# A change to a kernel

A Trainium2 kernel in Tile. Each change is traced through the code before it is run; then its result is given, and at the end why.

## The inputs

The reference program's inputs, by name, type and shape:

~~~text
x: float32 [3327, 1024]
adj: float32 [3327, 3327]
L0_gnn_adj_scaling_factor: float32 []
L0_gnn_weight: float32 [1024, 1024]
L0_gnn_wgt_alpha: float32 []
L0_gnn_act_alpha: float32 []
L0_gnn_act_alpha2: float32 []
L1_gnn_W: float32 [8, 1024, 64]
L1_gnn_a1: float32 [8, 64]
L1_gnn_a2: float32 [8, 64]
L1_gnn_W1: float32 [256, 512]
L1_gnn_b1: float32 [256]
L1_gnn_W2: float32 [256, 256]
L1_gnn_b2: float32 [256]
L1_gnn_W3: float32 [512, 256]
L1_gnn_b3: float32 [512]
L1_gnn_W4: float32 [1024, 512]
L1_gnn_b4: float32 [1024]
~~~

## The kernel

This version passes the check below.

~~~python
from contextlib import ExitStack
import concourse.bass as bass
import concourse.tile as tile
from concourse import mybir
from concourse._compat import with_exitstack
from concourse.masks import make_identity
F32 = mybir.dt.float32
BF16 = mybir.dt.bfloat16
F32R = mybir.dt.float32r
U8 = mybir.dt.uint8
I8 = mybir.dt.int8
AF = mybir.ActivationFunctionType
ALU = mybir.AluOpType
AX = mybir.AxisListType
PSUM = bass.MemoryType.PSUM
DRAM = bass.MemoryType.DRAM
P = 128
N = 3327
T = (N + P - 1) // P
NP = T * P
TH = T // 2
F = 1024
KF = F // P
FC = F // 512
NH = 8
HD = 64
EMB = NH * HD
HC = HD + 1
HW = 4 * HC
NPAIR = NH // 2
D1, D2, D3 = 256, 256, 512
EPS = 1e-5
SLOPE = 0.2
ROUND = 12582912.0
QA = 15.0
QW = 7.0
SUBS = [range(0, 7), range(7, 13), range(13, 20), range(20, 26)]
PARTS = SUBS
GT = 2
def rows_of(t):
    return min(P, N - t * P)
def row_pieces(t):
    n = rows_of(t)
    m = n - n % 16
    return [r for r in (slice(0, m), slice(m, n)) if r.stop > r.start]
@with_exitstack
def two_layer_kernel(
    ctx: ExitStack,
    tc: tile.TileContext,
    x: bass.AP,
    adj: bass.AP,
    adj_t: bass.AP,
    asf: bass.AP,
    w0: bass.AP,
    wgt_alpha: bass.AP,
    act_alpha: bass.AP,
    act_alpha2: bass.AP,
    w_heads: bass.AP,
    a1: bass.AP,
    a2: bass.AP,
    w1t: bass.AP,
    b1: bass.AP,
    w2t: bass.AP,
    b2: bass.AP,
    w3t: bass.AP,
    b3: bass.AP,
    w4t: bass.AP,
    b4: bass.AP,
    out: bass.AP,
):
    nc = tc.nc
    const = ctx.enter_context(tc.tile_pool(name="const", bufs=1))
    dram = ctx.enter_context(tc.tile_pool(name="dram", bufs=1, space=DRAM))
    small = ctx.enter_context(tc.tile_pool(name="small", bufs=4))
    ident = const.tile([P, P], F32, name="ident")
    make_identity(nc, ident)
    ident_b = const.tile([P, P], BF16, name="ident_b")
    nc.vector.tensor_copy(ident_b, ident)
    ones = const.tile([P, P], F32, name="ones")
    nc.gpsimd.memset(ones, 1.0)
    x1_d = dram.tile([NP, F], F32, name="x1_d")
    mask_d = dram.tile([T, P, T, P], U8, name="mask_d")
    feat_d = dram.tile([T, NH, P, HW], F32, name="feat_d")
    dsum_d = dram.tile([T, NPAIR, P, HW], F32, name="dsum_d")
    src_d = [dram.tile([NH, len(sub) * P], F32, name=f"src_d{i}") for i, sub in enumerate(SUBS)]
    enc_d = dram.tile([NP, EMB], F32, name="enc_d")
    const.tile([P, 120], F32, name="gap")
    ndst = const.tile([P, T, NH], F32, name="ndst")
    ratio = const.tile([P, T, NH], F32, name="ratio")
    def reciprocal(t, name):
        r = const.tile([P, 1], F32, name=name)
        nc.vector.reciprocal(r, t)
        return r
    def scaled(t, c, name):
        r = const.tile([P, 1], F32, name=name)
        nc.vector.tensor_scalar(r, t, c, None, ALU.mult)
        return r
    def load_rows(dst, ap, t):
        if rows_of(t) < P:
            nc.vector.memset(dst, 0.0)
        for r in row_pieces(t):
            nc.sync.dma_start(dst[r], ap[t * P + r.start : t * P + r.stop, :])
    def inverse_std(var, n, eps, tag):
        v, s, r, q = (small.tile([P, n], F32, tag=tag + c, name=tag + c) for c in "vsrq")
        nc.vector.tensor_scalar(v, var, eps, None, ALU.add)
        nc.scalar.activation(s, v, AF.Sqrt)
        nc.vector.reciprocal(r, s)
        nc.vector.tensor_tensor(q, v, r, ALU.mult)
        nc.vector.tensor_tensor(q, q, s, ALU.add)
        nc.vector.tensor_scalar(q, q, 0.5, None, ALU.mult)
        nc.vector.reciprocal(r, q)
        return r
    def statistics(stats, src, ordered=False):
        for c in range(FC):
            ins = nc.vector.bn_stats(stats[:, c, :], src[:, c * 512 : (c + 1) * 512])
            if ordered:
                tc.keep_in_program_order(ins)
    def normalised(dst, src):
        stats = small.tile([P, FC, 6], F32, tag="stats", name="stats")
        statistics(stats, src)
        mv = small.tile([P, 2], F32, tag="mv", name="mv")
        nc.vector.bn_aggr(mv, stats.rearrange("p c s -> p (c s)"))
        r = inverse_std(mv[:, 1:2], 1, EPS, "ln")
        nc.vector.tensor_scalar(dst, src, mv[:, 0:1], r, ALU.subtract, ALU.mult)
    def normaliser(mv, n, eps, factor, tag):
        rs = inverse_std(mv[:, :, 1], n, eps, tag)
        nc.vector.tensor_scalar(rs, rs, factor, None, ALU.mult)
        nb = small.tile([P, n], F32, tag=f"{tag}n", name=f"{tag}n")
        nc.vector.scalar_tensor_tensor(nb, mv[:, :, 0], -1.0, rs, ALU.mult, ALU.mult)
        return rs, nb
    def large(stack, name, shape, dtype=F32):
        pool = tc.tile_pool(name=name, bufs=1, side="right", reuse_waits="tile")
        return stack.enter_context(pool).tile(shape, dtype, name=name)
    with tc.tile_pool(name="wh", bufs=1, reuse_waits="tile") as whp, tc.tile_pool(
        name="at", bufs=2, reuse_waits="tile"
    ) as atp, tc.tile_pool(name="mm", bufs=2, space=PSUM) as mm_ps:
        def adjacency(t, js, mk):
            nj = len(js)
            r = slice(js[0], js[0] + nj)
            at = atp.tile([P, 7, P], F32, tag="at", name="at", bufs=3)[:, :nj]
            nc.sync.dma_start(at, adj_t[t][:, r, :])
            hi = atp.tile([P, 7, P], F32R, tag="hi", name="hi")[:, :nj]
            ins = nc.scalar.copy(hi, at)
            if t == 0:
                tc.keep_in_program_order(ins)
            lo = atp.tile([P, 7, P], F32R, tag="lo", name="lo")[:, :nj]
            nc.vector.tensor_tensor(lo, at, hi.bitcast(F32), ALU.subtract)
            nc.vector.tensor_scalar(mk[:, r], at, 0.0, None, ALU.is_gt)
            if js is PARTS[-1]:
                if t == T - 1:
                    nc.vector.memset(mk[:, :, rows_of(t) :], 1)
                nc.gpsimd.dma_start(mask_d[t], mk)
            return hi, lo
        def adjacencies():
            for t in range(T):
                mk = atp.tile([P, T, P], U8, tag="mk", name="mk")
                for js in PARTS:
                    yield adjacency(t, js, mk)
        columns = adjacencies()
        row = const.tile([1, 4], F32, name="row")
        for i, ap in enumerate((asf, wgt_alpha, act_alpha, act_alpha2)):
            nc.gpsimd.dma_start(row[:, i : i + 1], ap.rearrange("(o d) -> o d", o=1))
        every = const.tile([P, 4], F32, name="every")
        row_ps = mm_ps.tile([P, F], F32, tag="mm", name="row_ps")
        nc.tensor.matmul(row_ps[:, :4], ones[:1], row, start=True, stop=True)
        nc.vector.tensor_copy(every, row_ps[:, :4])
        asf_t, wa_t, aa_t, aa2_t = (every[:, i : i + 1] for i in range(4))
        r_asf = reciprocal(asf_t, "r_asf")
        r_wa = reciprocal(wa_t, "r_wa")
        r_aa = reciprocal(aa_t, "r_aa")
        r_aa2 = reciprocal(aa2_t, "r_aa2")
        act_delta = scaled(aa_t, 1.0 / QA, "act_delta")
        wgt_delta = scaled(wa_t, 1.0 / QW, "wgt_delta")
        sup_delta = scaled(aa2_t, 1.0 / QA, "sup_delta")
        to_q = scaled(r_aa, QA, "to_q")
        to_w = scaled(r_wa, QW, "to_w")
        to_s = const.tile([P, 1], F32, name="to_s")
        nc.vector.tensor_tensor(to_s, act_delta, wgt_delta, ALU.mult)
        nc.vector.tensor_scalar(to_s, to_s, r_aa2, QA, ALU.mult, ALU.mult)
        w_life = ExitStack()
        w = large(w_life, "w", [P, KF, F])
        with tc.tile_pool(name="s1", bufs=2, reuse_waits="tile") as s1, tc.tile_pool(
            name="s1_tp", bufs=2, space=PSUM, reuse_waits="tile"
        ) as tp_ps:
            w_int = s1.tile([P, KF, F], BF16, name="w_int", bufs=1)
            w_stats = s1.tile([P, KF, FC, 6], F32, name="w_stats", bufs=1)
            def average(col, tag):
                ps = mm_ps.tile([P, F], F32, tag="mm", name=f"{tag}p")
                nc.tensor.matmul(ps[:, 0:1], ones, col, start=True, stop=True)
                r = small.tile([P, 1], F32, name=tag)
                nc.vector.tensor_scalar(r, ps[:, 0:1], 1.0 / P, None, ALU.mult)
                return r
            ready = {}
            def fetch(t0):
                xs = s1.tile([P, GT, F], F32, name="xs")
                mv = s1.tile([P, GT, 2], F32, name="mv")
                for q, t in enumerate(range(t0, t0 + GT)):
                    load_rows(xs[:, q], x, t)
                return xs, mv
            def measure(group, q, ordered=False):
                xs, mv = group
                stats = s1.tile([P, FC, 6], F32, name="stats1")
                statistics(stats, xs[:, q], ordered)
                nc.vector.bn_aggr(mv[:, q], stats.rearrange("p c s -> p (c s)"))
            def normalise(group, t0):
                xs, mv = group
                rs, nb = normaliser(mv, GT, EPS, to_q, "l0")
                for q in range(GT):
                    ready[t0 + q] = xs[:, q], rs[:, q : q + 1], nb[:, q : q + 1]
            def load(t0):
                group = fetch(t0)
                for q in range(GT):
                    measure(group, q)
                normalise(group, t0)
            def quantise(t):
                xs, rs, nb = ready.pop(t)
                xb = s1.tile([P, F], U8, name="xb")
                nc.scalar.activation(xb, xs, AF.Relu, bias=nb, scale=rs)
                xq = s1.tile([P, F], BF16, name="xq")
                nc.vector.tensor_scalar(xq, xb, QA, None, ALU.min)
                return xq
            def transposed(xq):
                tp = tp_ps.tile([P, KF, P], BF16, name="tp")
                for k in range(KF):
                    nc.tensor.transpose(tp[:, k, :], xq[:, k * P : (k + 1) * P], ident_b)
                xqt = s1.tile([P, KF, P], BF16, name="xqt")
                nc.scalar.copy(xqt, tp)
                return xqt
            load(0)
            for k in range(KF):
                nc.sync.dma_start(w[:, k, :], w0[k * P : (k + 1) * P, :])
            xqs = {t: quantise(t) for t in range(GT)}
            xqts = {t: transposed(xqs.pop(t)) for t in range(GT)}
            for k in range(KF):
                statistics(w_stats[:, k], w[:, k, :])
            w_mv = small.tile([P, 2], F32, name="w_mv")
            nc.vector.bn_aggr(w_mv, w_stats.rearrange("p k c s -> p (k c s)"))
            mean = average(w_mv[:, 0:1], "w_mean")
            dev = small.tile([P, 1], F32, name="w_dev")
            nc.vector.tensor_scalar(dev, w_mv[:, 0:1], mean, None, ALU.subtract)
            nc.vector.scalar_tensor_tensor(dev, dev, dev, w_mv[:, 1:2], ALU.mult, ALU.add)
            var = average(dev, "w_var")
            whole = small.tile([P, 1, 2], F32, name="whole")
            nc.vector.tensor_copy(whole[:, :, 0], mean)
            nc.vector.tensor_scalar(whole[:, :, 1], var, F * F / (F * F - 1.0), None, ALU.mult)
            w_rs, w_nb = normaliser(whole, 1, 0.0, to_w, "w")
            group = fetch(GT)
            for c in range(FC):
                r = slice(c * 512, (c + 1) * 512)
                for k in range(KF):
                    if c == 1 and k % 4 == 2:
                        measure(group, k // 4, ordered=True)
                    wb = s1.tile([P, F], I8, tag="sb", name="wb")[:, :512]
                    if k % 4 == 3:
                        nc.vector.tensor_scalar(wb, w[:, k, r], mean, w_rs, ALU.subtract, ALU.mult)
                    else:
                        nc.scalar.activation(wb, w[:, k, r], AF.Identity, bias=w_nb, scale=w_rs)
                    nc.vector.tensor_scalar(w_int[:, k, r], wb, QW, -QW, ALU.min, ALU.max)
            normalise(group, GT)
            w_life.close()
            supp = ExitStack()
            s_int = [large(supp, f"s_int{t}", [P, F], F32R) for t in reversed(range(T))][::-1]
            whead = whp.tile([P, KF, EMB], F32, name="whead")
            a1_t = whp.tile([P, EMB], F32, name="a1_t")
            a2_t = whp.tile([P, EMB], F32, name="a2_t")
            def product(t, mm, c):
                for k in range(KF):
                    nc.tensor.matmul(
                        mm[:, c * 512 : (c + 1) * 512],
                        xqts[t][:, k, :],
                        w_int[:, k, c * 512 : (c + 1) * 512],
                        start=(k == 0),
                        stop=(k == KF - 1),
                    )
            mms = {t: mm_ps.tile([P, F], F32, tag="mm", name="mm") for t in range(GT)}
            for c in range(FC):
                for t in range(GT):
                    product(t, mms[t], c)
            for t in range(T):
                if t % GT == 0 and 0 < t < T - GT:
                    load(t + GT)
                if t == GT:
                    nc.sync.dma_start(whead, w_heads.rearrange("(k p) e -> p k e", p=P))
                    nc.sync.dma_start(a1_t, a1.partition_broadcast(P))
                    nc.sync.dma_start(a2_t, a2.partition_broadcast(P))
                if t == T - 2:
                    part = next(columns)
                if t + GT < T:
                    xqs[t + GT] = quantise(t + GT)
                if GT <= t + 1 < T:
                    xqts[t + 1] = transposed(xqs.pop(t + 1))
                if t < GT:
                    mm = mms[t]
                else:
                    mm = mm_ps.tile([P, F], F32, tag="mm", name="mm")
                    for c in range(FC):
                        product(t, mm, c)
                del xqts[t]
                sb = s1.tile([P, F], U8, tag="sb", name="sb")
                nc.scalar.activation(sb, mm, AF.Relu, scale=to_s)
                nc.vector.tensor_scalar(s_int[t], sb, QA, None, ALU.min)
        with tc.tile_pool(name="s2", bufs=2, reuse_waits="tile") as s2, tc.tile_pool(
            name="s2_tp", bufs=2, space=PSUM, reuse_waits="tile"
        ) as tp_ps, tc.tile_pool(name="s2_wh", bufs=2, space=PSUM, reuse_waits="tile") as wh_ps:
            def heads(t, h):
                ht = s2.tile([P, KF, P], F32, name="ht", bufs=1)
                for g in range(KF // 4):
                    tp = tp_ps.tile([P, 4, P], F32, tag="tp2", name="tp2")
                    for q in range(4):
                        k = 4 * g + q
                        nc.tensor.transpose(tp[:, q, :], h[:, k * P : (k + 1) * P], ident)
                    nc.scalar.activation(ht[:, 4 * g : 4 * g + 4, :], tp, AF.Relu)
                whm = wh_ps.tile([P, EMB], F32, name="whm")
                for k in range(KF):
                    nc.tensor.matmul(whm, ht[:, k, :], whead[:, k, :], start=(k == 0), stop=(k == KF - 1))
                wht = s2.tile([P, EMB], F32, name="wht", bufs=1)
                nc.scalar.copy(wht, whm)
                src = small.tile([P, NH], F32, name="src")
                dst = small.tile([P, NH], F32, name="dst")
                for a_t, e in ((a1_t, src), (a2_t, dst)):
                    prod = s2.tile([P, EMB], F32, name="prod", bufs=1)
                    nc.vector.tensor_tensor(prod, wht, a_t, ALU.mult)
                    nc.vector.tensor_reduce(
                        e, prod.rearrange("p (h d) -> p h d", d=HD), AX.X, ALU.add
                    )
                nc.vector.tensor_scalar(ndst[:, t], dst, -1.0, None, ALU.mult)
                nc.scalar.activation(ratio[:, t], src, AF.Exp, scale=1.0 - SLOPE)
                sp = tp_ps.tile([P, 4, P], F32, tag="tp2", name="sp")
                nc.tensor.transpose(sp[:NH, 0, :], src, ident)
                srct = s2.tile([NH, P], F32, name="srct")
                nc.scalar.copy(srct, sp[:NH, 0, :])
                for sub, d in zip(SUBS, src_d):
                    if t in sub:
                        nc.gpsimd.dma_start(d[:, (t - sub[0]) * P : (t - sub[0] + 1) * P], srct)
                ft = s2.tile([P, NH, 2, HC], F32, name="ft", bufs=1)
                wh3 = wht.rearrange("p (h d) -> p h d", d=HD)
                for q, slope in enumerate((1.0, SLOPE)):
                    nc.scalar.activation(ft[:, :, q, HD], dst, AF.Exp, scale=slope)
                    nc.vector.tensor_tensor(
                        ft[:, :, q, :HD], wh3, ft[:, :, q, HD:].to_broadcast([P, NH, HD]), ALU.mult
                    )
                fw = s2.tile([P, NH, 2, 2 * HC], F32R, name="fw", bufs=1)
                f2 = ft.rearrange("p h q c -> p h (q c)")
                nc.scalar.copy(fw[:, :, 0], f2)
                nc.vector.tensor_tensor(fw[:, :, 1], f2, fw[:, :, 0].bitcast(F32), ALU.subtract)
                dw = s2.tile([P, NPAIR, 2, 2, HC], F32R, name="dw", bufs=1)
                for q in range(2):
                    nc.scalar.copy(
                        dw[:, :, q],
                        fw[:, :, q, HC:].bitcast(F32).rearrange("p (g e) c -> p g e c", e=2),
                    )
                nc.gpsimd.dma_start(
                    feat_d[t].rearrange("h p c -> p h c"),
                    fw.bitcast(F32).rearrange("p h q c -> p h (q c)"),
                )
                nc.gpsimd.dma_start(
                    dsum_d[t].rearrange("g p c -> p g c"),
                    dw.bitcast(F32).rearrange("p g q e c -> p g (q e c)"),
                )
            before = None
            for t in range(T):
                xt = s2.tile([P, F], F32, name="xt2")
                load_rows(xt, x, t)
                mm = mm_ps.tile([P, F], F32, tag="mm", name="mm2")
                for js in PARTS:
                    hi, lo = part
                    part = next(columns, None)
                    for q, j in enumerate(js):
                        for which in (hi, lo):
                            for c in range(FC):
                                nc.tensor.matmul(
                                    mm[:, c * 512 : (c + 1) * 512],
                                    which[:, q, :],
                                    s_int[j][:, c * 512 : (c + 1) * 512],
                                    start=(j == 0 and which is hi),
                                    stop=(j == T - 1 and which is lo),
                                )
                y = s2.tile([P, F], F32, name="y")
                nc.scalar.activation(y, mm, AF.Copy, scale=r_asf)
                nc.vector.tensor_scalar(y, y, asf_t, sup_delta, ALU.mult, ALU.mult)
                nc.vector.tensor_tensor(xt, xt, y, ALU.add)
                nc.gpsimd.dma_start(x1_d[t * P : (t + 1) * P, :], xt)
                normalised(y, xt)
                if before is not None:
                    heads(*before)
                before = (t, y)
            heads(*before)
    supp.close()
    halves = [(SUBS[0], SUBS[1]), (SUBS[2], SUBS[3])]
    units = [(c, g) for c in range(2) for g in range(NPAIR)]
    attends = [(c, g, e, si) for c, g in units for e in range(2) for si in range(2)]
    STEPS = 4 * T
    EDGE = 13 * T
    START = T - 2
    FRONT = 4
    LATE = 2 * T + START
    wide = ctx.enter_context(ExitStack())
    xs = large(wide, "xs", [P, 7, 2, 2 * HC])
    masks = [None, large(wide, "mask1", [P, 6, T, P], U8)]
    early = ExitStack()
    dw = large(early, "dw", [P, T, HW], F32R)
    f_even = large(early, "f_even", [P, T, HW], F32R)
    masks[0] = large(early, "mask0", [P, 7, T, P], U8)
    with tc.tile_pool(name="f1", bufs=1, reuse_waits="tile") as f1p, tc.tile_pool(
        name="sel", bufs=4, reuse_waits="tile"
    ) as selp, tc.tile_pool(name="srow", bufs=2, reuse_waits="tile") as srowp, tc.tile_pool(name="mf", bufs=2, reuse_waits="tile") as mfp, tc.tile_pool(
        name="md", bufs=2, reuse_waits="tile"
    ) as mdp, tc.tile_pool(name="s3", bufs=1, reuse_waits="tile") as s3, tc.tile_pool(
        name="s3_acc", bufs=7, space=PSUM, reuse_waits="tile"
    ) as acc_ps, tc.tile_pool(name="s3_m", bufs=1, space=PSUM, reuse_waits="tile") as m_ps:
        f_odd = f1p.tile([P, T, HW], F32R, name="f_odd")
        def load_features(dst, ap, h, pieces):
            for js in pieces:
                r = slice(js[0], js[-1] + 1)
                nc.sync.dma_start(dst[:, r].bitcast(F32), ap[r, h].rearrange("t p c -> p t c"))
        def load_mask(si, sub):
            for b, t in enumerate(sub):
                nc.sync.dma_start(masks[si][:, b], mask_d[t])
        def load_src(i):
            c, g, e, si = attends[i]
            nb = len(halves[c][si])
            srow = srowp.tile([P, 7, P], F32, name="srow")
            nc.sync.dma_start(
                srow[:, :nb].rearrange("p b i -> p (b i)"),
                src_d[2 * c + si][2 * g + e].partition_broadcast(P),
            )
            return srow
        def all_edges():
            for u, (c, g) in enumerate(units):
                blocks = [t for sub in halves[c] for t in sub]
                resident = u == 0 or units[u - 1][0] == c
                md = mdp.tile([P, 13, 2 * HC], F32, tag="md", name="md")
                mds.append(md)
                def mask_of(i):
                    if resident:
                        return masks[0][:, i] if i < 7 else masks[1][:, i - 7]
                    mask = s3.tile([P, T, P], U8, tag="mask1", name="mask1", bufs=2)
                    nc.sync.dma_start(mask, mask_d[blocks[i]])
                    return mask
                upcoming = mask_of(0)
                for i in range(len(blocks)):
                    mask = upcoming
                    if i + 1 < len(blocks):
                        upcoming = mask_of(i + 1)
                    ps = m_ps.tile([P, 512], F32, tag="mps", name="mps")[:, :HW]
                    for j in range(T):
                        if j % TH == 0:
                            mf = mfp.tile([P, TH, P], F32R, tag="mf", name="mf")
                            nc.scalar.copy(mf, mask[:, j : j + TH, :])
                        nc.tensor.matmul(ps, mf[:, j % TH, :], dw[:, j, :], start=(j == 0), stop=(j == T - 1))
                        if j == T - 1:
                            if i in (0, 7):
                                part = mdp.tile([P, 7, 2, 2 * HC], F32, tag="part", name="part", bufs=1)
                            nc.scalar.copy(part[:, i % 7], ps.rearrange("p (q c) -> p q c", q=2))
                            if i in (6, 12):
                                r = slice(i - i % 7, i + 1)
                                n = i % 7 + 1
                                nc.vector.tensor_tensor(md[:, r], part[:, :n, 0], part[:, :n, 1], ALU.add)
                        yield
        def edge_steps(n):
            if n < START:
                return min(n, START)
            if n < LATE:
                return START + (EDGE - START) * (n - START) // (LATE - START)
            u, m = divmod(n - LATE, STEPS)
            if u == len(units) - 1:
                return EDGE * len(units)
            first = min(T, max(0, (m - 6) * 2))
            return EDGE * (u + 1) + first + (EDGE - T) * max(0, m - 19) // (STEPS - 19)
        mds = []
        late = None
        edges = all_edges()
        done = 0
        def close(h, sub, su, md):
            nb = len(sub)
            up, dn = su[:, :nb, 0], su[:, :nb, 1]
            for b, t in enumerate(sub):
                nc.scalar.activation(up[:, b], up[:, b], AF.Copy, scale=ratio[:, t, h : h + 1])
            nc.vector.tensor_tensor(dn, md, dn, ALU.subtract)
            nc.vector.tensor_tensor(up, up, dn, ALU.add)
            rs = small.tile([P, 7, 1], F32, tag="rs", name="rs")
            nc.vector.reciprocal(rs[:, :nb], up[:, :, HD:])
            ht = s3.tile([P, 7, HD], F32, tag="ht3", name="ht3", bufs=2)
            for b in range(nb):
                nc.scalar.activation(ht[:, b], up[:, b, :HD], AF.Copy, scale=rs[:, b])
            ex = s3.tile([P, 7, HD], F32, tag="ex", name="ex")
            nc.scalar.activation(ex[:, :nb], ht[:, :nb], AF.Relu, scale=-1.0)
            nc.scalar.activation(ex[:, :nb], ex[:, :nb], AF.Exp, scale=-1.0)
            nc.vector.scalar_tensor_tensor(ht[:, :nb], ex[:, :nb], -1.0, ht[:, :nb], ALU.add, ALU.max)
            nc.gpsimd.dma_start(
                enc_d[sub[0] * P : (sub[-1] + 1) * P, h * HD : (h + 1) * HD].rearrange(
                    "(b p) d -> p b d", p=P
                ),
                ht[:, :nb],
            )
        old, young = PARTS[:3], [range(20, 24), range(24, 25), range(25, 26)]
        load_mask(0, SUBS[0])
        srow = load_src(0)
        load_features(f_even, feat_d, 0, old)
        load_features(dw, dsum_d, 0, old)
        load_mask(1, SUBS[1])
        for js in young:
            load_features(f_even, feat_d, 0, [js])
            load_features(dw, dsum_d, 0, [js])
        load_features(f_odd, feat_d, 1, old + young)
        for i, (c, g, e, si) in enumerate(attends):
            if i == len(attends) - 1:
                early.close()
                mlp = ctx.enter_context(ExitStack())
                def nodes(name):
                    n = large(mlp, name, [P, T * HW])
                    return (
                        n[:, : 4 * EMB].rearrange("p (q e) -> p q e", q=4),
                        n[:, 4 * EMB : 4 * (EMB + F)].rearrange("p (q e) -> p q e", q=4),
                    )
                weights = large(mlp, "weights", [P, T * HW])
                enc_x1 = [nodes("nodes0")]
                rest = large(mlp, "rest", [P, 7 * NP // 4])
                bb4 = rest[:, :F]
                bb1, bb2, bb3 = (rest[:, F + 4 * q : F + 4 * q + 4] for q in range(3))
                h1_0 = rest[:, F + 16 : F + 16 + D1 // P * 512].rearrange("p (m c) -> p m c", c=512)
                enct0 = rest[:, 2 * F + 16 : 2 * F + 16 + EMB // P * 512].rearrange(
                    "p (k c) -> p k c", c=512
                )
                w_at = iter((0, EMB * D1 // P, (EMB * D1 + D1 * D2) // P, (EMB * D1 + D1 * D2 + D2 * D3) // P))
                def weight(ap, k, m):
                    at = next(w_at)
                    wt = weights[:, at : at + k * m].rearrange("p (k m) -> p k m", k=k)
                    nc.sync.dma_start(wt, ap.rearrange("(k p) m -> p k m", p=P))
                    return wt
                def load_nodes(i, t0):
                    enc, x1 = enc_x1[i]
                    for q, t in enumerate(range(t0, min(t0 + 4, T))):
                        nc.sync.dma_start(enc[:, q, :], enc_d[t * P : (t + 1) * P, :])
                    for q, t in enumerate(range(t0, min(t0 + 4, T))):
                        nc.sync.dma_start(x1[:, q, :], x1_d[t * P : (t + 1) * P, :])
                load_nodes(0, 0)
                w1 = weight(w1t, EMB // P, D1)
                with nc.allow_non_contiguous_dma(reason="biases of a few hundred elements"):
                    for bb, ap in ((bb1, b1), (bb2, b2), (bb3, b3)):
                        m = ap.shape[0] // P
                        nc.sync.dma_start(bb[:, :m], ap.rearrange("(m p) -> p m", p=P))
                w2, w3 = weight(w2t, D1 // P, D2), weight(w3t, D2 // P, D3)
                w4 = weight(w4t, D3 // P, F)
                nc.sync.dma_start(bb4, b4.partition_broadcast(P))
                def first_layer():
                    for k in range(EMB // P):
                        tp = m_ps.tile([P, 512], F32, tag="mps", name="tp0")
                        for q in range(4):
                            nc.tensor.transpose(
                                tp[:, q * P : (q + 1) * P],
                                enc_x1[0][0][:, q, k * P : (k + 1) * P],
                                ident,
                            )
                        nc.scalar.copy(enct0[:, k], tp)
                        yield
                    for m in range(D1 // P):
                        ps = m_ps.tile([P, 512], F32, tag="mps", name="h0_ps")
                        for k in range(EMB // P):
                            nc.tensor.matmul(
                                ps,
                                w1[:, k, m * P : (m + 1) * P],
                                enct0[:, k],
                                start=(k == 0),
                                stop=(k == EMB // P - 1),
                            )
                            if k == EMB // P - 1:
                                nc.scalar.activation(
                                    h1_0[:, m], ps, AF.Relu, bias=bb1[:, m : m + 1]
                                )
                            yield
                first_group = first_layer()
            h = 2 * g + e
            sub, mask = halves[c][si], masks[si]
            nb = len(sub)
            f = f_odd if e else f_even
            srow_next = load_src(i + 1) if i + 1 < len(attends) else None
            accs = [acc_ps.tile([P, HW], F32, tag="acc", name="acc") for _ in sub]
            for j in range(T):
                n = i * T + j
                k, m = divmod(n - 20, 2 * T)
                if m == 0 and 1 <= k < 2 * len(units) - 1:
                    ck, gk = units[(k + 1) // 2]
                    load_features(f_even if k % 2 else f_odd, feat_d, 2 * gk + (k + 1) % 2, [range(T)])
                u, m = divmod(n - LATE, STEPS)
                if m == 0 and 0 <= u < len(units) - 1:
                    load_features(dw, dsum_d, units[u + 1][1], PARTS)
                if n in (STEPS * NPAIR - T, STEPS * NPAIR):
                    si1 = (n - (STEPS * NPAIR - T)) // T
                    load_mask(si1, halves[1][si1])
                sel = selp.tile([P, 7, P], F32R, tag="sel", name="sel")
                nc.vector.scalar_tensor_tensor(
                    sel[:, :nb],
                    srow[:, :nb],
                    ndst[:, j, h : h + 1],
                    mask[:, :, j, :],
                    ALU.is_gt,
                    ALU.mult,
                )
                for b in range(nb):
                    nc.tensor.matmul(
                        accs[b], sel[:, b, :], f[:, j, :], start=(j == 0), stop=(j == T - 1)
                    )
                while done < edge_steps(n + 1):
                    next(edges)
                    done += 1
                    if done % T == 0:
                        break
                if i == len(attends) - 1 and FRONT <= j and (j < FRONT + 4 or j % 2 == 0):
                    next(first_group, None)
                if j == START and late is not None:
                    late()
                    late = None
            srow = srow_next
            md = mds[i // 4][:, sub[0] - 13 * c : sub[0] - 13 * c + nb, e * HC : (e + 1) * HC]
            for b in range(nb):
                nc.scalar.copy(xs[:, b], accs[b].rearrange("p (q c) -> p q c", q=2))
            su = s3.tile([P, 7, 2, HC], F32, tag="su", name="su")
            s2d = su.rearrange("p b q c -> p b (q c)")
            nc.vector.tensor_tensor(s2d[:, :nb], xs[:, :nb, 0], xs[:, :nb, 1], ALU.add)
            late = lambda h=h, sub=sub, su=su, md=md: close(h, sub, su, md)
            if e == 1:
                late()
                late = None
    with tc.tile_pool(name="s4", bufs=2, reuse_waits="tile") as s4, tc.tile_pool(
        name="s4_ps", bufs=4, space=PSUM, reuse_waits="tile"
    ) as ps_p, tc.tile_pool(name="s4_o", bufs=2, space=PSUM, reuse_waits="tile") as o_ps:
        enc_x1.append(nodes("nodes1"))
        def dense(xt, k_n, wt, bt, m_n, cols, tag):
            yt = s4.tile([P, m_n, 512], F32, tag=tag, name=tag)
            for m in range(m_n):
                ps = ps_p.tile([P, 512], F32, tag="ps", name=f"{tag}_ps")
                for k in range(k_n):
                    nc.tensor.matmul(
                        ps[:, :cols],
                        wt[:, k, m * P : (m + 1) * P],
                        xt[:, k, :cols],
                        start=(k == 0),
                        stop=(k == k_n - 1),
                    )
                nc.scalar.activation(
                    yt[:, m, :cols], ps[:, :cols], AF.Relu, bias=bt[:, m : m + 1]
                )
            return yt
        for g, t0 in enumerate(range(0, T, 4)):
            tiles = range(t0, min(t0 + 4, T))
            cols = len(tiles) * P
            enc, x1 = enc_x1[g % 2]
            if t0 + 4 < T:
                load_nodes((g + 1) % 2, t0 + 4)
            if g == 0:
                h1 = h1_0
            else:
                enct = s4.tile([P, EMB // P, 512], F32, name="enct")
                for k in range(EMB // P):
                    tp = ps_p.tile([P, 512], F32, tag="ps", name="tp4")
                    for q, t in enumerate(tiles):
                        nc.tensor.transpose(
                            tp[:, q * P : (q + 1) * P], enc[:, q, k * P : (k + 1) * P], ident
                        )
                    nc.scalar.copy(enct[:, k, :cols], tp[:, :cols])
                h1 = dense(enct, EMB // P, w1, bb1, D1 // P, cols, "h1")
            h2 = dense(h1, D1 // P, w2, bb2, D2 // P, cols, "h2")
            h3 = dense(h2, D2 // P, w3, bb3, D3 // P, cols, "h3")
            for q, t in enumerate(tiles):
                nc.vector.tensor_tensor(x1[:, q, :], x1[:, q, :], bb4, ALU.add)
                ps = o_ps.tile([P, F], F32, name="o")
                for c in range(FC):
                    for k in range(D3 // P):
                        nc.tensor.matmul(
                            ps[:, c * 512 : (c + 1) * 512],
                            h3[:, k, q * P : (q + 1) * P],
                            w4[:, k, c * 512 : (c + 1) * 512],
                            start=(k == 0),
                            stop=(k == D3 // P - 1),
                        )
                yo = s4.tile([P, F], F32, name="yo")
                for c in [slice(0, 512), slice(512, F)] if t == T - 1 else [slice(0, F)]:
                    nc.vector.tensor_tensor(yo[:, c], ps[:, c], x1[:, q, c], ALU.add)
                    for r in row_pieces(t):
                        nc.sync.dma_start(out[t * P + r.start : t * P + r.stop, c], yo[r, c])
def kernel(**inputs):
    import numpy as np
    import concourse.bacc as bacc
    from concourse.bass_utils import run_bass_kernel_spmd
    a = {name: np.asarray(v) for name, v in inputs.items()}
    adj_t = np.pad(a["adj"].T, ((0, NP - N), (0, NP - N)))
    given = {
        "x": a["x"],
        "adj": np.pad(a["adj"], ((0, 0), (0, NP - N))),
        "adj_t": adj_t.reshape(T, P, T, P).transpose(2, 1, 0, 3),
        "asf": a["L0_gnn_adj_scaling_factor"].reshape(1),
        "w0": a["L0_gnn_weight"],
        "wgt_alpha": a["L0_gnn_wgt_alpha"].reshape(1),
        "act_alpha": a["L0_gnn_act_alpha"].reshape(1),
        "act_alpha2": a["L0_gnn_act_alpha2"].reshape(1),
        "w_heads": a["L1_gnn_W"].transpose(1, 0, 2).reshape(F, EMB),
        "a1": a["L1_gnn_a1"].reshape(EMB),
        "a2": a["L1_gnn_a2"].reshape(EMB),
        "w1t": a["L1_gnn_W1"].T,
        "b1": a["L1_gnn_b1"],
        "w2t": a["L1_gnn_W2"].T,
        "b2": a["L1_gnn_b2"],
        "w3t": a["L1_gnn_W3"].T,
        "b3": a["L1_gnn_b3"],
        "w4t": a["L1_gnn_W4"].T,
        "b4": a["L1_gnn_b4"],
    }
    nc = bacc.Bacc("TRN2", target_bir_lowering=False, num_devices=1)
    arrays, args = {}, []
    for name, v in given.items():
        v = np.ascontiguousarray(v)
        arrays[f"in_{name}"] = v
        args.append(
            nc.dram_tensor(f"in_{name}", v.shape, mybir.dt.from_np(v.dtype), kind="ExternalInput").ap()
        )
    args.append(nc.dram_tensor("out_0", (N, F), F32, kind="ExternalOutput").ap())
    with tile.TileContext(nc) as tc:
        two_layer_kernel(tc, *args)
    return run_bass_kernel_spmd(nc, [arrays], core_ids=[0]).results[0]["out_0"]
~~~

## The check

Each version is built for the chip and then run in the instruction-level simulator with its race detector on. The run must end, and the outputs must be finite and agree with the reference within bounds. A version can fail by a data race, a semaphore race, a deadlock, NaN or inf, wrong values, a read of memory that it has not written, or a refusal by the build. The simulator fills memory that was never written with NaN and refuses most reads of bytes that still belong to an earlier tile. Tile gives a tile its slot at its first write; tiles of one tag take their slots in the order in which the code first writes them, while other ready work may be reordered; a deadlock over slots is found when the kernel is built. The race detector takes semaphore waits and drains, with what follows from them, as order. Queue order serves between TensorE's matmuls and transposes, except in the row-tile case below; on another engine it does not order a compute instruction's write after an earlier compute instruction's read, whatever the distance. It also counts as data races, when nothing orders them, two engines on one PSUM bank and 32-partition quadrant, reads included; two matmuls from different row tiles of one tiling mode into one bank and quadrant; and two Pool instructions in which different Q7 cores both read or both write the same 16 partitions, the cores being counted from each operand's start partition. A wait on an engine's compute instruction covers its earlier compute instructions. Most reads of SBUF or PSUM bytes last written under another tensor's name are refused, padding included.

## Change 1, to the kernel above

~~~diff
--- before.py
+++ after.py
@@ -393,7 +393,8 @@
     EDGE = 13 * T
     START = T - 2
     FRONT = 4
-    LATE = 2 * T + START
+    LATE = 62
+    LAST = 14
     wide = ctx.enter_context(ExitStack())
     xs = large(wide, "xs", [P, 7, 2, 2 * HC])
     masks = [None, large(wide, "mask1", [P, 6, T, P], U8)]
@@ -462,37 +463,64 @@
                 return min(n, START)
             if n < LATE:
                 return START + (EDGE - START) * (n - START) // (LATE - START)
-            u, m = divmod(n - LATE, STEPS)
-            if u == len(units) - 1:
-                return EDGE * len(units)
+            u = min((n - LATE) // STEPS, len(units) - 2)
+            m = n - LATE - STEPS * u
+            span = STEPS + (LAST if u == len(units) - 2 else 0)
             first = min(T, max(0, (m - 6) * 2))
-            return EDGE * (u + 1) + first + (EDGE - T) * max(0, m - 19) // (STEPS - 19)
+            rest = (EDGE - T) * max(0, m - 19) // (span - 19)
+            return EDGE * (u + 1) + first + min(rest, EDGE - T)
         mds = []
-        late = None
         edges = all_edges()
         done = 0
-        def close(h, sub, su, md):
+        def close(i):
+            c, g, e, si = attends[i]
+            h = 2 * g + e
+            sub = halves[c][si]
             nb = len(sub)
+            md = mds[i // 4][:, sub[0] - 13 * c : sub[0] - 13 * c + nb, e * HC : (e + 1) * HC]
+            sums = EDGE * (i // 4) + (EDGE if si else 7 * T)
+            yield 0
+            su = s3.tile([P, 7, 2, HC], F32, tag="su", name="su")
+            s2d = su.rearrange("p b q c -> p b (q c)")
+            pin(nc.vector.tensor_tensor(s2d[:, :nb], xs[:, :nb, 0], xs[:, :nb, 1], ALU.add))
             up, dn = su[:, :nb, 0], su[:, :nb, 1]
             for b, t in enumerate(sub):
                 nc.scalar.activation(up[:, b], up[:, b], AF.Copy, scale=ratio[:, t, h : h + 1])
-            nc.vector.tensor_tensor(dn, md, dn, ALU.subtract)
-            nc.vector.tensor_tensor(up, up, dn, ALU.add)
+            yield sums
+            pin(nc.vector.tensor_tensor(dn, md, dn, ALU.subtract))
+            yield 0
+            pin(nc.vector.tensor_tensor(up, up, dn, ALU.add))
+            yield 0
             rs = small.tile([P, 7, 1], F32, tag="rs", name="rs")
-            nc.vector.reciprocal(rs[:, :nb], up[:, :, HD:])
+            pin(nc.vector.reciprocal(rs[:, :nb], up[:, :, HD:]))
             ht = s3.tile([P, 7, HD], F32, tag="ht3", name="ht3", bufs=2)
             for b in range(nb):
                 nc.scalar.activation(ht[:, b], up[:, b, :HD], AF.Copy, scale=rs[:, b])
             ex = s3.tile([P, 7, HD], F32, tag="ex", name="ex")
             nc.scalar.activation(ex[:, :nb], ht[:, :nb], AF.Relu, scale=-1.0)
             nc.scalar.activation(ex[:, :nb], ex[:, :nb], AF.Exp, scale=-1.0)
-            nc.vector.scalar_tensor_tensor(ht[:, :nb], ex[:, :nb], -1.0, ht[:, :nb], ALU.add, ALU.max)
+            yield 0
+            pin(
+                nc.vector.scalar_tensor_tensor(
+                    ht[:, :nb], ex[:, :nb], -1.0, ht[:, :nb], ALU.add, ALU.max
+                )
+            )
             nc.gpsimd.dma_start(
                 enc_d[sub[0] * P : (sub[-1] + 1) * P, h * HD : (h + 1) * HD].rearrange(
                     "(b p) d -> p b d", p=P
                 ),
                 ht[:, :nb],
             )
+        def pin(ins):
+            tc.keep_in_program_order(ins)
+        closing = []
+        def close_more():
+            if closing and closing[0][1] <= done:
+                gen = closing[0][0]
+                need = next(gen, None)
+                closing[0] = gen, need
+                if need is None:
+                    closing.pop(0)
         old, young = PARTS[:3], [range(20, 24), range(24, 25), range(25, 26)]
         load_mask(0, SUBS[0])
         srow = load_src(0)
@@ -608,20 +636,16 @@
                         break
                 if i == len(attends) - 1 and FRONT <= j and (j < FRONT + 4 or j % 2 == 0):
                     next(first_group, None)
-                if j == START and late is not None:
-                    late()
-                    late = None
+                every = 2 if len(closing) > 1 else 3
+                if j % every == every - 1:
+                    close_more()
             srow = srow_next
-            md = mds[i // 4][:, sub[0] - 13 * c : sub[0] - 13 * c + nb, e * HC : (e + 1) * HC]
             for b in range(nb):
                 nc.scalar.copy(xs[:, b], accs[b].rearrange("p (q c) -> p q c", q=2))
-            su = s3.tile([P, 7, 2, HC], F32, tag="su", name="su")
-            s2d = su.rearrange("p b q c -> p b (q c)")
-            nc.vector.tensor_tensor(s2d[:, :nb], xs[:, :nb, 0], xs[:, :nb, 1], ALU.add)
-            late = lambda h=h, sub=sub, su=su, md=md: close(h, sub, su, md)
-            if e == 1:
-                late()
-                late = None
+            gen = close(i)
+            closing.append((gen, next(gen)))
+        while closing:
+            close_more()
     with tc.tile_pool(name="s4", bufs=2, reuse_waits="tile") as s4, tc.tile_pool(
         name="s4_ps", bufs=4, space=PSUM, reuse_waits="tile"
     ) as ps_p, tc.tile_pool(name="s4_o", bufs=2, space=PSUM, reuse_waits="tile") as o_ps:
~~~

### Trace

Step 1. The diff, hunk by hunk.
- Constants: `LATE` goes from 2*26+24 = 76 to 62, and `LAST = 14` is new. They touch the edge schedule and the `dw` reload point.
- `edge_steps`: new ramp, with `u` clamped to 6 and the last span 118.
- `close` becomes a generator. It touches `su`, `rs`, `ht3`, `ex`, `md`, `xs` and `enc_d`. Five VectorE instructions go through `pin`.
- `closing` and `close_more` form a queue gated on `done`.
- Attend loop: `late` is removed, `close_more` is called at every second or third j, and the name `every` is rebound.
- Tail: `su` and its add leave the loop end, and `while closing` drains the queue inside the pool block.

Step 2. Constants: T=26, EDGE=338, STEPS=104, START=24, 32 attends, n from 0 to 831. `dw` is reloaded when `divmod(n - LATE, STEPS)` gives m=0 and u in 0..6, so at n=62, 166, ..., 686. Does every edge step of the old unit precede the reload in the code?
First trip: `edge_steps(59)`=313, but the loop breaks at 312 (12*26). Then n=59 gives 321, n=60 gives 329, and n=61 asks for 338 and reaches it. The load at n=62 stands before that trip's edges, and `edge_steps(63)` is still 338.
Middle: at m=103 the sum is 26 + 312*84//85 = 26+308, which is 4 short; the next trip adds 4 and hits a multiple of 338. Negative u for n<62 is excluded by `0 <= u`. Unit u+1 starts only when m exceeds 6. The reload is placed correctly.

Step 3. The last unit: u stays 6, m = n-686, span 118. `rest` is 312*98//99 = 308 at m=117 and 312 at m=118, after which `min(rest, EDGE - T)` caps it. So `done` reaches 338*8 = 2704 at n=803. The generator yields 8*13*26 = 2704 times, so `next(edges)` never raises StopIteration. `early.close()` comes at n=806, after the last read of `dw`. Attend 30 is the last reader of `masks[0]`, and attend 31 has e=1 and uses `f_odd`. Nothing later reads the freed tiles.

Step 4. Masks: `load_mask(0, halves[1][0])` is at n=390 and the second at n=416. Unit 3 edges now run from n=276 to 373, and attend 14 ends at 389. Unit 4 starts near n=380 before the reload; would it read old masks? `resident` is false there, since units[3][0] is 0 and c is 1, so it streams from `mask_d` with two slots. Unit 5 starts after n=478, when both resident masks hold the second half.

Step 5. `xs` is one tile, rewritten at each attend's end. Previously the add followed the copies at once; now it sits in the generator's first resumed step. If that step slipped past the next attend's copies, the wrong sums would be read. Each generator needs one initial `next` and five `close_more` successes: su, subtract, add, reciprocal, final.
- close(0), appended after n=25: call at n=28 reads `xs` and returns need 182. `done` is 181 at n=42 and 182 at n=43, j=17, where a call falls: subtract. j=20 and j=23 take two more.
- Attend 1 ends and rewrites `xs`; close(0) no longer needs it. Queue length is 2, so `every` is 2, and j=1 of attend 2 finishes close(0). Length 1 gives j=2: close(1) reads `xs`. Need 338 is met at n=61, so j=11, 14, 17, 20 finish it before attend 2 ends.

Step 6. Middle units: close(4) needs 520, reached near n=124, before its append at 130. close(5) needs 676, reached at n=165, j=9 of attend 6; its `xs` read was at j=2, and it ends at j=20. The others need no wait and end at j=14.

Step 7. Last unit: close(28) needs 2366+182. 312*(m-19)//99 >= 156 holds at m=69, about n=754; its calls begin at n=756. close(29) reads `xs` at n=782 and waits for 2704, reached at n=803, which is j=23 of attend 30, a call point: subtract. Attend 30's copies follow. In attend 31, j=1, 3, 5 finish close(29); close(30) reads `xs` at j=8 and finishes at j=20, before attend 31's copies. The final `while closing` sees need 2704 <= done 2704, so it terminates. No `xs` read is late.

Step 8. `md`: is it written before the subtract? For si=0 the need is unit start plus 182, and `md[:, 0:7]` is written at i=6, j=25, before the 182nd yield. For si=1 the need is the whole unit. `mds[i // 4]` is indexed at append: unit u starts near n=104u-35, before 104u+26. The slices `sub[0] - 13 * c` are 0 or 7, with nb 7 or 6, inside 13.
Two `md` slots: unit u+2's first write is near n=104(u+2)+20. The last read of unit u's tile, in close(4u+3), is over by about 104(u+1)+14. The slot can be freed by earlier code.

Step 9. `su` and `ex` have one slot. The queue advances only its head, so one close ends before the next writes `su`; `ht3` and `rs` have more slots. Can the pins make a cycle? Each pinned instruction depends on `xs` copies, `md` writes or ScalarE steps written earlier. The accumulators of attend i+1 wait on the `xs` copies of i, which wait on the add of i-1, all earlier in the code. A program-order schedule therefore exists. The body of `keep_in_program_order` is not printed; the kernel already calls it on instructions of both engines.

Step 10. Ordering between engines: the add is VectorE reading what ScalarE wrote, and the next `xs` copies write after that read. These are tracked tile accesses, so waits are generated. Operands are the former ones, in SBUF, fp32. PSUM stays 7+1 banks, and no SBUF tile grows.

Step 11. Names: `every` was a const tile, but `asf_t` and its siblings were unpacked at once, and the name is not read again as a tile. `late` has no remaining use. `pin` is defined before any step of `close` that calls it runs. In `close`, c, g, e, si and h are local, so no late-binding mistake arises.

Step 12. `enc_d`: `load_nodes(0, 0)` at attend 31 reads rows of tiles 0..3, which belong to c=0 closes finished near n=430. Groups from tile 4 on are loaded after the drain loop, so close(31)'s store is earlier in the code. The row and column ranges are unchanged.

Step 13. Forecast: a pass is expected. The riskiest access is the delayed read of `xs` in `close`, closest around closes 29 and 30; `if closing and closing[0][1] <= done` with `done` at 2704 by n=803, plus the `every = 2` catch-up, puts each read before the rewriting copy. The residual risk is the scheduler's treatment of the pins.

Verdict before the run: it passes the check (chance of passing: 88 in 100).

### Result

The version passed the check.

## Why change 1 passed

A near version deadlocked:

~~~text
DeadlockException: Deadlock detected!
Tile mask1_12578 (needed by I-12579, InstDMACopy from kernel.py::439) is waiting for a slot of tag 'mask1' (without tag= or offset=, a tile's tag is its name) of pool 's3' (bufs=2); all of that tag's slots are held by mask1_12405, mask1_12407.
Tile md_9662 (needed by I-10388, InstTensorTensor from kernel.py::459) is waiting for a slot of tag 'md' (without tag= or offset=, a tile's tag is its name) of pool 'md' (bufs=2); all of that tag's slots are held by md_7226, md_8291.
[cut]
~~~

From that version to this one:

~~~diff
--- before.py
+++ after.py
@@ -637,5 +637,6 @@
                 if i == len(attends) - 1 and FRONT <= j and (j < FRONT + 4 or j % 2 == 0):
                     next(first_group, None)
-                if j % (2 if len(closing) > 1 else 3) == 2:
+                every = 2 if len(closing) > 1 else 3
+                if j % every == every - 1:
                     close_more()
             srow = srow_next
~~~

The retirement of `md` tiles was the easiest place to break. `md` has two slots, and unit 2's tile can take one only when the subtracts of closes 0 to 3 have read unit 0's. Those subtracts are issued only by `close_more()`, so it must keep firing with two closes queued. `if j % every == every - 1:` does that: remainder 1 for 2, remainder 2 for 3.

In the near version the test was `j % (2 if len(closing) > 1 else 3) == 2`. With two entries this is `j % 2 == 2`, never true. By the code, close(0) has one step left when close(1) is queued after attend 1. From then on nothing advances until `while closing:`, after all attends. Unit 2's `md` write then precedes in the code the subtracts that must free its slot. The message shows this: md_9662, needed by an `InstTensorTensor`, waits while md_7226 and md_8291 hold both slots. The waiting mask1_12578 is likely the streamed mask path backed up behind the same block; the message is cut.

The rule, two live tiles per tag at `bufs=2`, comes from the code and the message.

On a chip. No chip run of this version is shown, and a pass in the simulator leaves that open.

The trace in hindsight. The forecast was right. Steps 5 and 8 decided it. Step 5 runs the queue by hand through the two-entry case, where j=1 of attend 2 finishes close(0). Step 8 shows that the last read of a unit's `md` tile, over by about 104(u+1)+14, comes before unit u+2's first write near 104(u+2)+20. Recounted: 182 edge steps at n=43, 338 at n=61, 2704 at n=803, five successes per close; all hold. Step 13 ranks the delayed `xs` read first, while the near run broke on `md` slots, which step 8 had closed. Step 9 left the body of `keep_in_program_order` open as not printed; the pass settles that the pins make no cycle in this version.

To carry over. When release of a pool slot is moved into a queue advanced by a modulo test, evaluate that test for every modulus it can take, and check that each tile's last read is issued before the first write that needs its slot.
